# A change to a kernel

A Trainium2 kernel in raw Bass. Each change is traced through the code before it is run; then its result is given, and at the end why.

## The inputs

The reference program's inputs, by name, type and shape:

~~~text
x: float32 [6250, 128]
src: int32 [100000]
dst: int32 [100000]
edge_attr_16: float32 [100000, 16]
edge_type_8: int32 [100000]
edge_weight1: float32 [100000, 1]
L0_gnn_W_l: float32 [128, 128]
L0_gnn_b_l: float32 [128]
L0_gnn_W_r: float32 [128, 128]
L1_gnn_weight: float32 [8, 128, 128]
L1_gnn_bias: float32 [128]
L2_gnn_W: float32 [5, 256, 256]
L2_gnn_w_ih: float32 [768, 256]
L2_gnn_w_hh: float32 [768, 256]
L2_gnn_b_ih: float32 [768]
L2_gnn_b_hh: float32 [768]
L2_gnn_l0_w: float32 [256, 384]
L2_gnn_l0_b: float32 [256]
L2_gnn_l1_w: float32 [128, 256]
L2_gnn_l1_b: float32 [128]
L3_gnn_eW1: float32 [272, 128]
L3_gnn_eb1: float32 [128]
L3_gnn_eW2: float32 [128, 128]
L3_gnn_eb2: float32 [128]
L3_gnn_nW1: float32 [256, 128]
L3_gnn_nb1: float32 [128]
L3_gnn_nW2: float32 [128, 128]
L3_gnn_nb2: float32 [128]
~~~

## The kernel

This version passes the check below. Parts that the changes do not touch are left out, as marked.

~~~python
from contextlib import ExitStack
import concourse.bass as bass
from concourse import mybir
F32 = mybir.dt.float32
I32 = mybir.dt.int32
ALU = mybir.AluOpType
ACT = mybir.ActivationFunctionType
AX = mybir.AxisListType
D = 128
LANES = 125
TILES = 50
NODES = LANES * TILES
PAIRS = TILES // 2
# ... lines 14 to 17 left out
SLOT = 128
# ... lines 19 to 25 left out
HALF = 4
GROUP = 16
RING = 32
CHUNKS = -(-((EDGES + TILES * (SLOT - 1)) // SLOT) // RING) * RING
TURNS = CHUNKS // RING
# ... lines 31 to 36 left out
CREDIT = 8
# ... lines 38 to 46 left out
STATE = 2 * D
GATES = 3 * STATE
# ... lines 49 to 51 left out
    def __init__(self, eng, sem, start=0):
        self.eng, self.sem, self.done = eng, sem, start
# ... lines 54 to 59 left out
        self.count, self.unroll, self.before, self.after = count, unroll, before, after
# ... lines 61 to 74 left out
    def wait(self, eng, sem, i, off, per=1):
# ... lines 76 to 82 left out
    def sem(name):
        made.append(nc.alloc_semaphore(name))
        return made[-1]
# ... lines 86 to 95 left out
        x2=dram("x2", (NODES, D)),
        rel=dram("rel", (NODES * RELS, D)),
        state=[dram("state0", (NODES, STATE)), dram("state1", (NODES, STATE))],
# ... lines 99 to 103 left out
        sem = semaphores(nc, c)
# ... lines 105 to 126 left out
def sort_edges(nc, K, T, scattered, src, dst, edge_attr, edge_type, edge_weight):
    with ExitStack() as c:
        def sb(name, shape, dt=F32):
            return c.enter_context(nc.sbuf_tensor(name, shape, dt))
        sem = semaphores(nc, c)
        L, C = SLOT, COLS
        FIVE = 5
# ... lines 134 to 139 left out
        spare_i, spare, off_tile = sb("spare_i", [L, C], I32), sb("spare", [L, C]), sb("off_tile", [L, C])
        bucket = sb("bucket", [L, C])
        lane = [sb("dst_lane", [L, C]), sb("src_lane", [L, C])]
        row = [sb("dst_row", [L, C]), sb("src_row", [L, C])]
# ... lines 144 to 155 left out
        first, end, last = sb("first", [128, TILES]), sb("end", [128, TILES]), sb("last", [128, TILES])
# ... lines 157 to 166 left out
        cleared, keys_in, rest_in, attr_in = sem("cleared"), sem("keys_in"), sem("rest_in"), sem("attr_in")
# ... lines 168 to 175 left out
        passed, issued = sem("passed"), sem("issued")
# ... lines 177 to 413 left out
    return bass.RuntimeValue.of_register_unchecked(eng.to_reg(value)).with_bounds(min_val=low, max_val=high)
class Turn:
    def __init__(self, eng, rnd, i, rounds=1):
        self.eng, self.i = eng, i
        self.first = i if isinstance(i, int) else None
        total = rounds * (TURNS + 2)
        turn, two, pair = rnd * TURNS + i, rnd * TILES + 2 * i, rnd * PAIRS + i
        if not isinstance(turn, int):
            turn, two, pair = (held(eng, v, 0, k * total) for v, k in ((turn, 1), (two, 2), (pair, 1)))
        self.turn, self.two, self.pair = turn, two, pair
    def chunks(self, more=0):
        return self.first is None or self.first * RING + more < CHUNKS
    def has(self, b, back=0):
        return self.first is None or 0 <= 2 * self.first + b - LAG - back < TILES
    def place(self, b, back=0):
        return self.two + (b - LAG - back)
    def place_in_round(self, b, back=0):
        return 2 * self.i + (b - LAG - back)
    def half(self, h):
        return self.turn * (2 * GROUP // HALF) + h
    def chunk(self, r):
        return self.turn * RING + r
    def column(self, r, n):
        return bass.ds(self.i * RING + r, n)
def turns(eng, rnd, body, rounds=1):
# ... lines 439 to 449 left out
PE, DVE, ACTE, SPE = (mybir.EngineType.PE, mybir.EngineType.DVE, mybir.EngineType.Activation, mybir.EngineType.SP)
def columns_of_places(nc, eng, kind, K, turn, b, table="slot_col1", high=(TILES - 1) * SLOT):
    now, back = turn.has(b), turn.has(b, 1)
# ... lines 453 to 462 left out
        def sem(n):
            return make(f"{name}_{n}")
# ... lines 465 to 468 left out
        self.added = sem("added")
# ... lines 470 to 492 left out
class Late:
    def __init__(self, K, T, loaded, done):
        self.K, self.T, self.loaded, self.done = K, T, loaded, done
        self.read, self.at = 0, 0
    def load(self, sp, n):
        if self.read > 0:
            sp.wait_ge(self.done, 16 * self.read)
        sp.dma_start(self.K["late_rec"][:, 0:n, :].rearrange("p c w -> p (c w)"),
                     self.T["late"][:, self.read * REC2:(self.read + n) * REC2]).then_inc(self.loaded, 16)
        self.read += n
    def scatter(self, pool, n, nth):
        pool.wait_ge(self.loaded, 16 * nth)
        for c in range(n):
            pool.indirect_dma_start(
                out=self.T["slots2"],
# ... lines 508 to 514 stand in the diff
    else:
        pe.wait_ge(scaled, turn.half(h + 1))
    pe.wait_ge(S.added, turn.chunk((h - 1) * HALF) + CREDIT)
    for k in range(HALF):
# ... lines 519 to 530 stand in the diff
                      K["rec"][:, cols, 1:2].to_broadcast([128, HALF, LANES]), ALU.is_equal).then_inc(S.onehot, 1)
def build_first(dve, K, S):
    for q in range(AHEAD):
        build_onehots(dve, K, S, q, slice(q * HALF, (q + 1) * HALF))
def add_half(nc, dve, K, S, prod, turn, h, added_to):
    cols = numbers_of(nc, dve, DVE, K["chunk_col1"], turn.i * RING + h * HALF, HALF, (TILES - 1) * SLOT)
    dve.wait_ge(S.summed, turn.half(h + 1) + CREDIT)
    for k in range(HALF):
        dve.wait_ge(S.added, turn.chunk(h * HALF + k) + CREDIT)
        into, of = added_to(cols[k], prod[h % 2 * 2 + k // 2][:, k % 2 * STATE:k % 2 * STATE + STATE])
# ... lines 541 to 544 left out
    def sb(n, shape, dt=F32):
        return c.enter_context(nc.sbuf_tensor(f"{name}_{n}", shape, dt))
    make = semaphores(nc, c)
    def sem(n):
        return make(f"{name}_{n}")
    def bank(n):
        return c.enter_context(nc.psum_tensor(f"{name}_{n}", [128, 512], F32))
# ... lines 552 to 560 left out
        self.passed = sem("moment_passed")
    def moments(self, dve, y, n):
        step = Steps(dve, self.moment_step, n)
# ... lines 564 to 571 left out
        step = Steps(dve, self.scale_step, n)
# ... lines 573 to 575 left out
def layer0(nc, K, T, late, x, w_l, b_l, w_r, rel_weight):
    c, sb, sem, bank = phase(nc, "l0")
    with c:
# ... lines 579 to 581 left out
        xs, x1 = sb("xs", [LANES, D]), sb("x1", [LANES, D])
# ... lines 583 to 587 left out
        prod = [bank(f"prod{q}") for q in range(4)]
        trs, out_ps, rel_ps = bank("trs"), bank("out_ps"), [bank(f"rel_ps{q}") for q in range(2)]
        both_ps, x1t_ps = trs[:, 0:2 * SLOT].rearrange("p (k n) -> p k n", k=2), trs[:, 2 * SLOT:3 * SLOT]
        S = GatherSems(sem, "g")
        loaded, ones_set, zeroed = sem("loaded"), sem("ones_set"), sem("zeroed")
        mean_step, mean_ok, sum_step, square_ok, length_ok = (
            sem(n) for n in ("mean_step", "mean_ok", "sum_step", "square_ok", "length_ok"))
        cleared, xs_ok, o_ok, x1_kept = sem("cleared"), sem("xs_ok"), sem("o_ok"), sem("x1_kept")
        both_ps_ok, both_ok, out_ok, length_step, y_ok, x1_ok = (
            sem(n) for n in ("both_ps_ok", "both_ok", "out_ok", "length_step", "y_ok", "x1_ok"))
        x1t_ps_ok, x1t_ok, rel_ps_ok, rel_ok, stored = (
            sem(n) for n in ("x1t_ps_ok", "x1t_ok", "rel_ps_ok", "rel_ok", "stored"))
        block = c.enter_context(nc.Block())
        agg, state = K["agg"], K["state"]
        ahalves = halves_of(agg)
        FIRST = D // 2 + 1
        def sums(col, n=FIRST):
# ... lines 605 to 635 left out
        def _(pe):
            pe.sem_inc(S.summed, CREDIT)
            pe.wait_ge(ones_set, 2)
            def body(turn):
                for b in range(2):
                    now, back = columns_of_places(nc, pe, PE, K, turn, b)
                    for n in range(4):
# ... lines 643 to 661 left out
                        if n == 2 and now is not None:
                            pe.wait_ge(both_ok, turn.place(b) + 1)
                            pe.matmul(out_ps[0:LANES, 0:D], both_t[:, 0, 0:LANES], wl[:], start=True, stop=False)
                            pe.matmul(out_ps[0:LANES, 0:D], both_t[:, 1, 0:LANES], wr[:], start=False, stop=False)
# ... lines 666 to 672 stand in the diff
            def body(turn):
                for b in range(2):
                    now, back = columns_of_places(nc, act, ACTE, K, turn, b)
# ... lines 676 to 748 left out
class GatedWeights:
    def __init__(self, sb, sem, bank, K, w_ih, w_hh, b_ih, b_hh, l0_w, l1_w):
        self.K, self.biases = K, (b_ih, b_hh)
        self.plan = (("w_ih", w_ih, K["w_ih_t"]), ("w_hh", w_hh, K["w_hh_t"]), ("l0_w", l0_w, K["l0_t"]),
                     ("l1_w", l1_w, K["l1_t"]))
        self.raw, self.jobs = [], []
        for name, w, t in self.plan:
# ... lines 756 to 758 left out
            else:
                raw = sb(name, [128, rows, w.shape[1]])[:]
            self.raw.append(raw)
            for k in range(cols):
                for q in range(0, rows, 4):
# ... lines 764 to 778 stand in the diff
            if n >= 2:
                pe.wait_ge(self.tr_used, n - 1)
            for j, block in enumerate(blocks):
                last = pe.transpose(self.tr[n % 2][:, j * 128:(j + 1) * 128], block, self.K["ident"][:])
            last.then_inc(self.tr_ok, 1)
    def keep(self, act):
        for n, (blocks, dst) in enumerate(self.jobs):
            act.wait_ge(self.tr_ok, n + 1)
# ... lines 787 to 795 stand in the diff
        bias_all = sb("bias_all", [LANES, D])
        y, x2 = sb("y", [LANES, D]), sb("x2", [LANES, 2, D])
# ... lines 798 to 809 stand in the diff
            return agg[0:LANES, bass.ds(col, D)]
        @block.sync
        def _(sp):
            sp.dma_start(bias_all[:], bias.rearrange("(a f) -> a f", a=1).to_broadcast([LANES, D]))\
                .then_inc(loaded, 16)
# ... lines 815 to 841 left out
        def _(pe):
            pe.sem_inc(S.summed, CREDIT)
# ... lines 844 to 857 stand in the diff
        def _(act):
# ... lines 859 to 865 left out
            def body(turn):
                for b in range(2):
                    now, _ = columns_of_places(nc, act, ACTE, K, turn, b)
                    for n in range(4):
# ... lines 870 to 872 left out
                        if n == 1 and now is not None:
                            norm.deviation(act, K, turn.place(b))
# ... lines 875 to 882 stand in the diff
        @block.vector
        def _(dve):
            def body(turn):
                for b in range(2):
                    now, _ = columns_of_places(nc, dve, DVE, K, turn, b)
                    for n in range(4):
# ... lines 889 to 898 left out
                        if n == 1 and now is not None:
# ... lines 900 to 902 left out
                            norm.scaled(dve, x2[:, odd, :], y[:], turn.place(b)).then_inc(x2_ok, 1)
            dve.memset(zero_rows[:], 0.0).then_inc(zeros_made, 1)
            dve.sem_inc(S.added, CREDIT)
            build_first(dve, K, S)
            dve.wait_ge(loaded, 16)
            turns(dve, 0, body)
            gated.add_biases(dve)
# ... lines 910 to 951 stand in the diff
                sp.dma_start(b0[:], l0_b.rearrange("(q p) -> p q", p=128)).then_inc(loaded, 16)
            sp.dma_start(b1[:], l1_b.rearrange("(a f) -> a f", a=1).to_broadcast([LANES, D])).then_inc(loaded, 16)
            for k in range(2):
                sp.dma_start(w_edge[:, k, :], e_w1[k * D:(k + 1) * D, :]).then_inc(loaded, 16)
            sp.dma_start(b_edge[:], e_b1.rearrange("(a f) -> a f", a=1)).then_inc(loaded, 16)
            x2_rows, col_rows = (T[n].rearrange("(p t) f -> p t f", p=LANES) for n in ("x2", "xcol"))
            def weight(rnd):
                if rnd > 0:
                    sp.wait_ge(wt_ok, rnd)
                sp.dma_start(raw[:], w[rnd].rearrange("(s p) m -> p s m", p=128)).then_inc(raw_in, 16)
            weight(0)
            for rnd in range(LAST):
                into = T["state"][(rnd + 1) % 2].rearrange("(p t) w -> p t w", p=LANES)
                def body(turn):
                    for b in range(2):
# ... lines 967 to 973 stand in the diff
                late.load(sp, LATE_ROUND)
                turns(sp, rnd, body, rounds)
            def last_body(turn):
                for b in range(2):
                    odd = (b + 1) % 2
                    if turn.has(b, -1):
# ... lines 980 to 983 left out
                        sp.dma_start(xs[:, even, :], x2_rows[:, bass.ds(tile, 1), :].rearrange("p t f -> p (t f)"))\
                            .then_inc(xs_in[even], 16)
                    if turn.has(b, 1):
                        even = 1 - odd
                        tile = numbers_of(nc, sp, SPE, K["slot_tile1"], turn.place_in_round(b, 1), 1, TILES - 1)[0]
                        sp.wait_ge(proj_ok, turn.place_in_round(b, 1) + 1)
# ... lines 990 to 995 stand in the diff
        @block.gpsimd
        def _(pool):
            for rnd in range(rounds):
                table = T["state"][rnd % 2]
                if rnd > 0:
                    for q in range(2):
                        pool.wait_ge(stored[q], rnd * STORED + 16)
                gather_rows(pool, K, S, table, STATE, rnd)
# ... lines 1004 to 1016 stand in the diff
                    for m in range(2):
                        last = pe.transpose(rest[:, (m * 2 + s) * 128:(m * 2 + s + 1) * 128],
                                            raw[:, s, m * 128:(m + 1) * 128], K["ident"][:])
                last.then_inc(tr_ok, 1)
                pe.wait_ge(wt_ok, rnd + 1)
                for s in range(2):
                    for h in range(2):
                        for m in range(2):
                            last = pe.matmul(combined[2 * s + h][:, 0:GATES // 2], wt[:, m, s * 128:(s + 1) * 128],
                                             K["w_ih_t"][:, m, h * GATES // 2:(h + 1) * GATES // 2],
                                             start=(m == 0), stop=(m == 1))
# ... lines 1028 to 1043 stand in the diff
                    for b in range(2):
# ... lines 1045 to 1059 stand in the diff
                round_of(rnd)
            combine(LAST)
            def last_body(turn):
                for b in range(2):
                    now, back = columns_of_places(nc, pe, PE, K, turn, b)
# ... lines 1065 to 1083 stand in the diff
                            pe.matmul(proj_ps[0:LANES, 0, :], v, w_edge[:, 0, :], start=True, stop=False)
                            pe.matmul(proj_ps[0:LANES, 0, :], K["ones"][0:1, 0:LANES], b_edge[:],
# ... lines 1086 to 1116 stand in the diff
                        last = act.copy(w_comb[:, s, h * GATES // 2:(h + 1) * GATES // 2],
                                        combined[2 * s + h][:, 0:GATES // 2])
                last.then_inc(comb_ok, 1)
# ... lines 1120 to 1140 stand in the diff
                        now, _ = columns_of_places(nc, act, ACTE, K, turn, b)
                        odd = (b + 1) % 2
                        for n in range(4):
                            stage_next(act, K, S, 0, turn, 4 * b + n)
# ... lines 1145 to 1154 stand in the diff
            def last_body(turn):
                for b in range(2):
                    now, back = columns_of_places(nc, act, ACTE, K, turn, b)
                    odd = (b + 1) % 2
# ... lines 1159 to 1216 stand in the diff
                    for n in range(4):
                        if turn.chunks():
                            add_half(nc, dve, K, S, prod, turn, 4 * b + n, into)
                        if now is not None:
                            gate(turn, n, b, now)
            dve.sem_inc(S.added, CREDIT)
# ... lines 1223 to 1225 left out
            with dve.Fori(0, LAST) as rnd:
                turns(dve, rnd, body, rounds)
                dve.wait_ge(cleared, rnd * TILES + TILES)
            def last_body(turn):
                for b in range(2):
                    now, _ = columns_of_places(nc, dve, DVE, K, turn, b)
                    odd = (b + 1) % 2
# ... lines 1233 to 1250 stand in the diff
    with c:
        HALVES = CHUNKS // HALF
        W = HALF * D
# ... lines 1254 to 1263 left out
        pre1, hid, hid_t = sb("pre1", [128, W]), sb("hid", [128, 2, W]), sb("hid_t", [D, 2, HALF * SLOT])
# ... lines 1265 to 1269 left out
        onehot_ps, slots_ps, hid_ps, hid_t_ps, msg_ps, sum_ps = (
            bank(n) for n in ("onehot_ps", "slots_ps", "hid_ps", "hid_t_ps", "msg_ps", "sum_ps"))
        loaded, zeroed = sem("loaded"), sem("zeroed")
        slots_in = [sem(f"slots_in{q}") for q in range(DEEP)]
        idx_ok, issued, onehot_ok = sem("idx_ok"), sem("issued"), sem("onehot_ok")
        tr_ps_ok, tr_ok = sem("tr_ps_ok"), sem("tr_ok")
        hid_ps_ok, pre1_ok, hid_ok = sem("hid_ps_ok"), sem("pre1_ok"), sem("hid_ok")
        hid_t_ps_ok, hid_t_ok = sem("hid_t_ps_ok"), sem("hid_t_ok")
        msg_ps_ok, pre2_ok, msg_ok = sem("msg_ps_ok"), sem("pre2_ok"), sem("msg_ok")
        sum_ok, added = sem("sum_ok"), sem("added")
        hidn_ps_ok, hidn_ok, yn_ps_ok, y_step = sem("hidn_ps_ok"), sem("hidn_ok"), sem("yn_ps_ok"), sem("y_step")
        x4_ok, stored = sem("x4_ok"), [sem("stored0"), sem("stored1")]
# ... lines 1282 to 1284 left out
        sums = K["state"]
        line = Pipeline(HALVES, DEEP, LEAD, 4 * NODE_LAG - 1)
        number, exists, wait_half, run = line.number, line.exists, line.wait, line.run
        def place(i, off, n, back=0):
            k = off // 4 - NODE_LAG - back
            if off % 4 != n or (i is None and not 0 <= k < TILES):
                return None
            return k if i is None else i * (DEEP // 4) + k
# ... lines 1293 to 1424 left out
            def step(i, off):
                if exists(i, off + 3):
                    q = (off + 3) % FETCH
                    wait_slots(act, i, off + 3)
                    wait_half(act, pre1_ok, i, off - 1)
                    act.copy(idx[:, q * HALF:(q + 1) * HALF], slots[:, (off + 3) % DEEP, :, 0]).then_inc(idx_ok, 1)
                if exists(i, off + 1):
                    b = (off + 1) % 2
                    wait_half(act, tr_ps_ok, i, off + 1)
                    wait_half(act, hid_ps_ok, i, off - 1)
                    act.copy(onehot_t[:, b, :], onehot_ps[0:LANES, :])
                    act.copy(slots_t[:, b, :], slots_ps[0:HALF * REC2, 0:SLOT]).then_inc(tr_ok, 1)
                if exists(i, off - 1):
                    wait_half(act, hid_t_ps_ok, i, off - 1)
                    wait_half(act, msg_ps_ok, i, off - 3)
                    act.copy(hid_t[:, (off - 1) % 2, :], hid_t_ps[:]).then_inc(hid_t_ok, 1)
                if exists(i, off):
                    wait_half(act, pre1_ok, i, off)
                    wait_half(act, hid_t_ps_ok, i, off - 2)
                    act.activation(hid[:, off % 2, :], pre1[:], ACT.Silu).then_inc(hid_ok, 1)
                if exists(i, off - 2):
                    wait_half(act, pre2_ok, i, off - 2)
                    wait_half(act, sum_ok, i, off - 4)
                    act.activation(msg[:, off % 2, :], pre2[:], ACT.Silu).then_inc(msg_ok, 1)
                k = place(i, off, 0, 1)
                if k is not None:
                    norm.deviation(act, K, k)
                k = place(i, off, 1)
                if k is not None:
                    act.wait_ge(hidn_ps_ok, k + 1)
                    if i is not None or k > 0:
                        act.wait_ge(yn_ps_ok, k)
                    act.activation(hidn[:, 0:LANES], hidn_ps[:, 0:LANES], ACT.Silu, bias=b1n[:]).then_inc(hidn_ok, 1)
# ... lines 1458 to 1512 left out
def gnn(nc, x, src, dst, edge_attr_16, edge_type_8, edge_weight1, L0_gnn_W_l, L0_gnn_b_l, L0_gnn_W_r,
# ... lines 1514 to 1516 left out
    with ExitStack() as c:
        K = {}
# ... lines 1519 to 1535 left out
        with ExitStack() as g:
            def scoped(*specs):
                for name, shape, *dt in specs:
                    K[name] = g.enter_context(nc.sbuf_tensor(name, shape, *(dt or [F32])))
# ... lines 1540 to 1546 stand in the diff
        edge_mlp(nc, K, T, late, sems("edge_row_in", FETCH), L3_gnn_eW1, L3_gnn_eW2, L3_gnn_eb2,
# ... lines 1548 to 1571 left out
~~~

## The check

Each version is built for the chip and then run in the instruction-level simulator with its race detector on. The run must end, and the outputs must be finite and agree with the reference within bounds. A version can fail by a data race, a semaphore race, a deadlock, NaN or inf, wrong values, a read of memory that it has not written, or a refusal by the build. The simulator fills memory that was never written with NaN and refuses most reads of bytes that still belong to an earlier tile.

## Change 1, to the kernel above

~~~diff
--- before.py
+++ after.py
@@ -508,7 +508,7 @@
                 out_offset=bass.IndirectOffsetOnAxis(ap=self.K["late_row"][:, self.at + c:self.at + c + 1], axis=0),
                 in_=self.K["late_rec"][:, c, :], in_offset=None).then_inc(self.done, 16)
         self.at += n
-def sum_half(pe, K, S, prod, turn, h, width, by_row, scaled=None):
+def sum_half(pe, K, S, prod, turn, h, width, scaled=None):
     pe.wait_ge(S.onehot, turn.half(h + 1))
     if scaled is None:
         pe.wait_ge(S.row_in[h], turn.turn * (16 * HALF) + 16 * HALF)
@@ -519,12 +519,7 @@
         r = h * HALF + k
         p = prod[h % 2 * 2 + k // 2][:, k % 2 * STATE:k % 2 * STATE + STATE]
         oh = K["onehot"][:, h % ONEHOTS, k, :]
-        if by_row:
-            last = pe.matmul(p[0:LANES, 0:width], oh, K["rows"][:, r, 0:width], start=True, stop=True)
-        else:
-            for s in range(2):
-                last = pe.matmul(p[:, s * SLOT:s * SLOT + LANES], K["rows"][:, r, s * D:(s + 1) * D], oh,
-                                 start=True, stop=True)
+        last = pe.matmul(p[0:LANES, 0:width], oh, K["rows"][:, r, 0:width], start=True, stop=True)
     last.then_inc(S.summed, 1)
 def build_onehots(dve, K, S, q, cols):
     dve.tensor_tensor(K["onehot"][:, q], K["iota_row"][:, None, 0:LANES].to_broadcast([128, HALF, LANES]),
@@ -666,7 +661,7 @@
                             pe.matmul(out_ps[0:LANES, 0:D], K["ones"][0:1, 0:LANES], bl[:], start=False, stop=True)\
                                 .then_inc(out_ok, 1)
                         if turn.chunks():
-                            sum_half(pe, K, S, prod, turn, 4 * b + n, D + 2, True)
+                            sum_half(pe, K, S, prod, turn, 4 * b + n, D + 2)
             turns(pe, 0, body)
         @block.scalar
         def _(act):
@@ -764,15 +759,15 @@
                     n = min(4, rows - q)
                     self.jobs.append(([raw[:, q + j, k * 128:(k + 1) * 128] for j in range(n)],
                                       t[:, k, q * 128:(q + n) * 128]))
-        self.b_raw = [sb("b_ih", [128, 6]), sb("b_hh", [128, 6])]
+        spare = K["rows"][0:1, :, D:STATE]
+        self.b_raw = [spare[:, k * (GATES // D):(k + 1) * (GATES // D), :] for k in range(2)]
         self.tr = [bank("tr0"), bank("tr1")]
         self.loaded, self.tr_ok, self.tr_used = sem("w_loaded"), sem("w_tr_ok"), sem("w_tr_used")
     def load(self, nc, sp):
         for (name, w, t), r in zip(self.plan, self.raw):
             sp.dma_start(r, w.rearrange("(q p) k -> p q k", p=128)).then_inc(self.loaded, 16)
-        with nc.allow_non_contiguous_dma(reason="a few biases by partition"):
-            for b, r in zip(self.biases, self.b_raw):
-                sp.dma_start(r[:], b.rearrange("(q p) -> p q", p=128)).then_inc(self.loaded, 16)
+        for b, r in zip(self.biases, self.b_raw):
+            sp.dma_start(r, b.rearrange("(a q f) -> a q f", a=1, f=D)).then_inc(self.loaded, 16)
     def transpose(self, pe):
         pe.wait_ge(self.loaded, 16 * 6)
         for n, (blocks, _) in enumerate(self.jobs):
@@ -787,9 +782,11 @@
             act.copy(dst, self.tr[n % 2][:, 0:len(blocks) * 128]).then_inc(self.tr_used, 1)
     def add_biases(self, dve):
         dve.wait_ge(self.loaded, 16 * 6)
-        dve.tensor_tensor(self.K["b_rz"][:], self.b_raw[0][:, 0:4], self.b_raw[1][:, 0:4], ALU.add)
-        dve.tensor_copy(self.K["b_n"][:, 0, :], self.b_raw[0][:, 4:6])
-        dve.tensor_copy(self.K["b_n"][:, 1, :], self.b_raw[1][:, 4:6])
+        rz, n = 2 * STATE // D, GATES // D
+        row = self.K["b_row"][:].rearrange("a (q f) -> a q f", f=D)
+        dve.tensor_tensor(row[:, 0:rz, :], self.b_raw[0][:, 0:rz, :], self.b_raw[1][:, 0:rz, :], ALU.add)
+        dve.tensor_copy(row[:, rz:n, :], self.b_raw[0][:, rz:n, :])
+        dve.tensor_copy(row[:, n:n + STATE // D, :], self.b_raw[1][:, rz:n, :])
 def layer1(nc, K, T, late, bias, w_ih, w_hh, b_ih, b_hh, l0_w, l1_w):
     c, sb, sem, bank = phase(nc, "l1")
     with c:
@@ -798,12 +795,11 @@
         zero_rows = sb("zero_rows", [LANES, TILES // 5, D])
         norm = Norm(sb, sem)
         prod = [bank(f"prod{q}") for q in range(4)]
-        tr = bank("tr")
         S = GatherSems(sem, "g")
         gated = GatedWeights(sb, sem, bank, K, w_ih, w_hh, b_ih, b_hh, l0_w, l1_w)
         loaded, zeros_made, zeroed, scaled = sem("loaded"), sem("zeros_made"), sem("zeroed"), sem("scaled")
         sum_step, y_ok, cleared = sem("sum_step"), sem("y_ok"), sem("cleared")
-        x2_ok, tr_ok, kept, stored = sem("x2_ok"), sem("tr_ok"), sem("kept"), [sem("stored0"), sem("stored1")]
+        x2_ok, kept, stored = sem("x2_ok"), sem("kept"), [sem("stored0"), sem("stored1")]
         block = c.enter_context(nc.Block())
         agg, state = K["agg"], K["state"]
         def sums(col):
@@ -844,14 +840,8 @@
             def body(turn):
                 for b in range(2):
                     for n in range(4):
-                        if n == 2 and turn.has(b):
-                            pe.wait_ge(x2_ok, turn.place(b) + 1)
-                            if turn.has(b, 1):
-                                pe.wait_ge(kept, turn.place(b))
-                            pe.transpose(tr[:, 0:LANES], x2[:, (b + 1) % 2, :], K["ident"][0:LANES, 0:LANES])\
-                                .then_inc(tr_ok, 1)
                         if turn.chunks():
-                            sum_half(pe, K, S, prod, turn, 4 * b + n, D, True, scaled=scaled)
+                            sum_half(pe, K, S, prod, turn, 4 * b + n, D, scaled=scaled)
             gated.transpose(pe)
             turns(pe, 0, body)
         @block.scalar
@@ -875,8 +865,8 @@
                             act.copy(sums(now), K["zeros"][0:LANES, 0:D])
                             act.copy(state[:, bass.ds(now + WIDE, SLOT)], K["zeros"][:, 0:SLOT]).then_inc(cleared, 1)
                         if n == 2 and now is not None:
-                            act.wait_ge(tr_ok, turn.place(b) + 1)
-                            act.copy(state[:, bass.ds(now, LANES)], tr[:, 0:LANES]).then_inc(kept, 1)
+                            act.wait_ge(x2_ok, turn.place(b) + 1)
+                            act.copy(state[0:LANES, bass.ds(now, D)], x2[:, (b + 1) % 2, :]).then_inc(kept, 1)
             stage_first(act, K, S, 2, 0)
             gated.keep(act)
             turns(act, 0, body)
@@ -910,42 +900,48 @@
 def layer2(nc, K, T, late, w, l0_b, l1_b, e_w1, e_b1, rounds):
     c, sb, sem, bank = phase(nc, "l2")
     with c:
-        raw, wt = sb("w_raw", [128, 2, STATE]), sb("w_t", [128, 2, STATE])
-        gr, gz, u, ng, dd, new = (sb(n, [128, 2, SLOT]) for n in ("gr", "gz", "u", "ng", "dd", "new"))
+        raw, vt = sb("w_raw", [128, 2, STATE]), sb("vt", [128, 4, SLOT])
+        wt = vt[:].rearrange("p (m s) n -> p m (s n)", m=2)
+        gates_rz, u, dd = (sb(n, [LANES, w_]) for n, w_ in (("rz", 2 * STATE), ("u", STATE), ("dd", STATE)))
+        ng, v_rows = u, gates_rz
         row = sb("row", [LANES, 2, STATE])
         b0, b1 = sb("b0", [128, 2]), sb("b1", [LANES, D])
         w_edge, b_edge = sb("w_edge", [D, 2, D]), sb("b_edge", [1, D])
-        xs, xt, hid = sb("xs", [LANES, 2, D]), sb("xt", [D, SLOT]), sb("hid", [D, 2, SLOT])
+        last_t, hid = sb("last_t", [D, 3, SLOT]), sb("hid", [D, 2, SLOT])
         y, x3, x3t = sb("y", [LANES, D]), sb("x3", [LANES, 2, D]), sb("x3t", [D, SLOT])
-        colrow = sb("colrow", [LANES, 2, D])
+        xs, colrow = (raw[0:LANES, k, :].rearrange("p (q f) -> p q f", q=2) for k in range(2))
         norm = Norm(sb, sem)
         prod = [bank(f"prod{q}") for q in range(4)]
-        rh, nz, trs, rest = bank("rh"), bank("nz"), bank("trs"), bank("rest")
+        rz_ps, nn_ps, trs, rest = bank("rz_ps"), bank("nn_ps"), bank("trs"), bank("rest")
         S = GatherSems(sem, "g")
         raw_in, tr_ok, wt_ok, prod_ok, comb_ok = (
             sem(n) for n in ("w_raw_in", "w_tr_ok", "w_t_ok", "w_prod_ok", "w_comb_ok"))
-        rh_ps, nz_ps = sem("rh_ps"), sem("nz_ps")
-        r_ok, z_ok, u_step, u_ok, n_ok = sem("r_ok"), sem("z_ok"), sem("u_step"), sem("u_ok"), sem("n_ok")
+        passed = sem("added_passed")
+        v_ok, vt_ps_ok, vt_ok, rz_ps_ok, nn_ps_ok = sem("v_ok"), sem("vt_ps_ok"), sem("vt_ok"), sem("rz_ps_ok"), sem("nn_ps_ok")
+        rz_ok, u_step, u_ok, n_ok = sem("rz_ok"), sem("u_step"), sem("u_ok"), sem("n_ok")
         new_step, new_ok, kept, cleared = sem("new_step"), sem("new_ok"), sem("kept"), sem("cleared")
-        rows_ps_ok, row_ok, stored = sem("rows_ps_ok"), sem("row_ok"), [sem("stored0"), sem("stored1")]
+        stored = [sem("stored0"), sem("stored1")]
         loaded, xs_in = sem("loaded"), [sem("xs_in0"), sem("xs_in1")]
-        xt_ps_ok, xt_ok, hid_ps_ok, hid_ok, y_ps_ok, y_step = (
-            sem(n) for n in ("xt_ps_ok", "xt_ok", "hid_ps_ok", "hid_ok", "y_ps_ok", "y_step"))
+        last_ps_ok, last_ok, hid_ps_ok, hid_ok, y_ps_ok, y_step = (
+            sem(n) for n in ("last_ps_ok", "last_ok", "hid_ps_ok", "hid_ok", "y_ps_ok", "y_step"))
         x3_ok, x3t_ps_ok, x3t_ok, proj_ps_ok, proj_ok = (
             sem(n) for n in ("x3_ok", "x3t_ps_ok", "x3t_ok", "proj_ps_ok", "proj_ok"))
         x3_kept, col_out = sem("x3_kept"), [sem("col_out0"), sem("col_out1")]
         block = c.enter_context(nc.Block())
         state, agg = halves_of(K["state"]), halves_of(K["agg"])
-        w_comb, w_hh = K["w_comb"], K["w_hh_t"]
-        r_b, h_b, n_b, z_b = (b[:, k * STATE:(k + 1) * STATE].rearrange("p (s n) -> p s n", s=2)
-                              for b, k in ((rh, 0), (rh, 1), (nz, 0), (nz, 1)))
-        xt_ps, x3t_ps, y_ps = (trs[:, k * SLOT:(k + 1) * SLOT] for k in range(3))
+        w_comb, w_hh, b_row = K["w_comb"], K["w_hh_t"], K["b_row"]
+        RZ = 2 * STATE
+        vt_ps = trs[:].rearrange("p (k n) -> p k n", k=4)
+        x3t_ps = rest[:, 0:SLOT]
         hid_ps, proj_ps = (rest[:, k * STATE:(k + 1) * STATE].rearrange("p (s n) -> p s n", s=2) for k in range(2))
-        combined = [rh, nz, trs, rest]
+        y_ps = rest[:, STATE:STATE + D]
+        combined = [rz_ps, nn_ps, trs, rest]
         LAST = rounds - 1
         STORED = 16 * PAIRS
-        def nodes(col):
-            return bass.ds(col, LANES)
+        def tile_rows(area, col):
+            return area[0:LANES, :, bass.ds(col, D)]
+        def halved(a):
+            return a.rearrange("p (s n) -> p s n", s=2)
         @block.sync
         def _(sp):
             with nc.allow_non_contiguous_dma(reason="a few biases by partition"):
@@ -967,7 +963,7 @@
                         if turn.has(b):
                             odd = (b + 1) % 2
                             tile = numbers_of(nc, sp, SPE, K["slot_tile1"], turn.place_in_round(b), 1, TILES - 1)[0]
-                            sp.wait_ge(row_ok, turn.place(b) + 1)
+                            sp.wait_ge(new_ok, turn.place(b) + 1)
                             sp.dma_start(into[:, bass.ds(tile, 1), :].rearrange("p t w -> p (t w)"), row[:, odd, :])\
                                 .then_inc(stored[odd], 16)
                 weight(rnd + 1)
@@ -990,6 +986,7 @@
                         sp.dma_start(col_rows[:, bass.ds(tile, 1), :].rearrange("p t f -> p (t f)"),
                                      colrow[:, even, :]).then_inc(col_out[even], 16)
             late.load(sp, LATE_LAST)
+            sp.wait_ge(wt_ok, rounds)
             turns(sp, LAST, last_body, rounds)
             for q in range(2):
                 sp.wait_ge(col_out[q], STORED)
@@ -1004,13 +1001,10 @@
                 late.scatter(pool, LATE_ROUND if rnd < LAST else LATE_LAST, 3 + rnd)
         @block.tensor
         def _(pe):
-            def product(b, gate, pairs):
-                for s in range(2):
-                    out = slice(gate * STATE + s * D, gate * STATE + (s + 1) * D)
-                    for n, (weight, of) in enumerate(pairs):
-                        last = pe.matmul(b[:, s, 0:LANES], weight[:, n % 2, out], of[n % 2],
-                                         start=(n == 0), stop=(n == len(pairs) - 1))
-                return last
+            def product(out, at, width, pairs, bias):
+                for n, (v, weight) in enumerate(pairs):
+                    pe.matmul(out, vt[:, v, 0:LANES], weight[:, v % 2, at:at + width], start=(n == 0), stop=False)
+                return pe.matmul(out, K["ones"][0:1, 0:LANES], b_row[:, bias:bias + width], start=False, stop=True)
             def combine(rnd):
                 pe.wait_ge(raw_in, rnd * 16 + 16)
                 for s in range(2):
@@ -1028,16 +1022,20 @@
                 last.then_inc(prod_ok, 1)
             def gates(turn, n, b, col, rnd):
                 place = turn.place(b)
-                sums, old = [agg[:, k, nodes(col)] for k in range(2)], [state[:, k, nodes(col)] for k in range(2)]
                 if n == 0:
                     if turn.first is not None and turn.place_in_round(b) == 0:
                         pe.wait_ge(comb_ok, rnd + 1)
-                    pe.wait_ge(S.added, turn.chunk(b * GROUP) + CREDIT)
-                    product(r_b, 0, [(w_comb, sums), (w_comb, sums), (w_hh, old), (w_hh, old)])
-                    product(h_b, 2, [(w_hh, old), (w_hh, old)]).then_inc(rh_ps, 1)
+                    pe.wait_ge(v_ok, place + 1)
+                    for k in range(4):
+                        last = pe.transpose(vt_ps[:, k, 0:LANES], v_rows[:, k * D:(k + 1) * D],
+                                            K["ident"][0:LANES, 0:LANES])
+                    last.then_inc(vt_ps_ok, 1)
                 if n == 1:
-                    product(n_b, 2, [(w_comb, sums), (w_comb, sums)])
-                    product(z_b, 1, [(w_comb, sums), (w_comb, sums), (w_hh, old), (w_hh, old)]).then_inc(nz_ps, 1)
+                    pe.wait_ge(vt_ok, place + 1)
+                    product(rz_ps[0:LANES, 0:RZ], 0, RZ, [(0, w_comb), (1, w_comb), (2, w_hh), (3, w_hh)], 0)\
+                        .then_inc(rz_ps_ok, 1)
+                    product(nn_ps[0:LANES, STATE:RZ], RZ, STATE, [(2, w_hh), (3, w_hh)], GATES)
+                    product(nn_ps[0:LANES, 0:STATE], RZ, STATE, [(0, w_comb), (1, w_comb)], RZ).then_inc(nn_ps_ok, 1)
             def round_of(rnd):
                 combine(rnd)
                 def body(turn):
@@ -1045,15 +1043,9 @@
                         now, _ = columns_of_places(nc, pe, PE, K, turn, b)
                         for n in range(4):
                             if turn.chunks():
-                                sum_half(pe, K, S, prod, turn, 4 * b + n, STATE, False)
+                                sum_half(pe, K, S, prod, turn, 4 * b + n, STATE)
                             if now is not None:
                                 gates(turn, n, b, now, rnd)
-                            if n == 3 and now is not None:
-                                pe.wait_ge(new_ok, turn.place(b) + 1)
-                                for s in range(2):
-                                    last = pe.transpose(trs[0:LANES, s * D:(s + 1) * D], new[:, s, 0:LANES],
-                                                        K["ident"][:])
-                                last.then_inc(rows_ps_ok, 1)
                 turns(pe, rnd, body, rounds)
             pe.sem_inc(S.summed, CREDIT)
             with pe.Fori(0, LAST) as rnd:
@@ -1065,19 +1057,34 @@
                     odd = (b + 1) % 2
                     for n in range(4):
                         if turn.chunks():
-                            sum_half(pe, K, S, prod, turn, 4 * b + n, STATE, False)
+                            sum_half(pe, K, S, prod, turn, 4 * b + n, STATE)
                         if n == 0 and back is not None:
+                            pe.wait_ge(last_ok, turn.place_in_round(b, 1) + 1)
+                            for s in range(2):
+                                for k in range(3):
+                                    last = pe.matmul(hid_ps[:, s, 0:LANES], K["l0_t"][:, k, s * 128:(s + 1) * 128],
+                                                     last_t[:, k, 0:LANES], start=(k == 0), stop=(k == 2))
+                            last.then_inc(hid_ps_ok, 1)
+                        if n == 1 and back is not None:
                             pe.wait_ge(hid_ok, turn.place_in_round(b, 1) + 1)
                             for k in range(2):
                                 last = pe.matmul(y_ps[0:LANES, :], hid[:, k, 0:LANES], K["l1_t"][:, k, :],
                                                  start=(k == 0), stop=(k == 1))
                             last.then_inc(y_ps_ok, 1)
-                        if n == 2 and back is not None:
+                        if now is not None:
+                            gates(turn, n, b, now, LAST)
+                        if n == 3 and back is not None:
                             pe.wait_ge(x3_ok, turn.place_in_round(b, 1) + 1)
-                            if now is not None:
-                                pe.wait_ge(xt_ok, turn.place_in_round(b) + 1)
                             pe.transpose(x3t_ps[:, 0:LANES], x3[:, 1 - odd, :], K["ident"][0:LANES, 0:LANES])\
                                 .then_inc(x3t_ps_ok, 1)
+                        if n == 3 and now is not None:
+                            if turn.first == 1:
+                                pe.wait_ge(loaded, 16 * 5)
+                            pe.wait_ge(xs_in[odd], (turn.i + (b - 2)) * 16 + 16)
+                            pe.wait_ge(new_ok, turn.place(b) + 1)
+                            for k, v in enumerate((row[:, odd, 0:D], row[:, odd, D:STATE], xs[:, odd, :])):
+                                last = pe.transpose(vt_ps[:, k, 0:LANES], v, K["ident"][0:LANES, 0:LANES])
+                            last.then_inc(last_ps_ok, 1)
                         if n == 3 and back is not None:
                             pe.wait_ge(x3t_ok, turn.place_in_round(b, 1) + 1)
                             v = x3t[:, 0:LANES]
@@ -1086,31 +1093,12 @@
                                       start=False, stop=True)
                             pe.matmul(proj_ps[0:LANES, 1, :], v, w_edge[:, 1, :], start=True, stop=True)\
                                 .then_inc(proj_ps_ok, 1)
-                        if now is not None:
-                            gates(turn, n, b, now, LAST)
-                        if n == 1 and now is not None:
-                            if turn.first == 1:
-                                pe.wait_ge(loaded, 16 * 5)
-                            if turn.has(b, 1):
-                                pe.wait_ge(y_step, turn.place_in_round(b, 1) * 2 + 1)
-                            pe.wait_ge(xs_in[odd], (turn.i + (b - 2)) * 16 + 16)
-                            pe.transpose(xt_ps[:, 0:LANES], xs[:, odd, :], K["ident"][0:LANES, 0:LANES])\
-                                .then_inc(xt_ps_ok, 1)
-                        if n == 3 and now is not None:
-                            pe.wait_ge(xt_ok, turn.place_in_round(b) + 1)
-                            pe.wait_ge(new_ok, turn.place(b) + 1)
-                            for s in range(2):
-                                for k in range(3):
-                                    v = xt[:, 0:LANES] if k == 2 else new[:, k, 0:LANES]
-                                    last = pe.matmul(hid_ps[:, s, 0:LANES], K["l0_t"][:, k, s * 128:(s + 1) * 128], v,
-                                                     start=(k == 0), stop=(k == 2))
-                            last.then_inc(hid_ps_ok, 1)
             turns(pe, LAST, last_body, rounds)
         @block.scalar
         def _(act):
             def combine(rnd):
                 act.wait_ge(tr_ok, rnd + 1)
-                act.copy(wt[:].rearrange("p m s -> p (m s)"), rest[:]).then_inc(wt_ok, 1)
+                act.copy(vt[:].rearrange("p k n -> p (k n)"), rest[:]).then_inc(wt_ok, 1)
                 act.wait_ge(prod_ok, rnd + 1)
                 for s in range(2):
                     for h in range(2):
@@ -1120,21 +1108,18 @@
             def gate(turn, n, b, col):
                 place = turn.place(b)
                 if n == 0:
-                    act.wait_ge(rh_ps, place + 1)
-                    act.activation(gr[:, 0, 0:LANES], r_b[:, 0, 0:LANES], ACT.Sigmoid, bias=K["b_rz"][:, 0:1])
-                    act.activation(gr[:, 1, 0:LANES], r_b[:, 1, 0:LANES], ACT.Sigmoid, bias=K["b_rz"][:, 1:2])\
-                        .then_inc(r_ok, 1)
+                    act.copy(halved(v_rows[:, STATE:2 * STATE]), tile_rows(state, col))
+                    act.wait_ge(S.added, turn.chunk(b * GROUP) + CREDIT)
+                    act.sem_inc(passed, 1)
+                    act.copy(halved(v_rows[:, 0:STATE]), tile_rows(agg, col)).then_inc(v_ok, 1)
+                    act.wait_ge(vt_ps_ok, place + 1)
+                    act.copy(vt[:, :, 0:LANES], vt_ps[:, :, 0:LANES]).then_inc(vt_ok, 1)
                 if n == 1:
-                    act.wait_ge(nz_ps, place + 1)
-                    act.activation(gz[:, 0, 0:LANES], z_b[:, 0, 0:LANES], ACT.Sigmoid, bias=K["b_rz"][:, 2:3])
-                    act.activation(gz[:, 1, 0:LANES], z_b[:, 1, 0:LANES], ACT.Sigmoid, bias=K["b_rz"][:, 3:4])\
-                        .then_inc(z_ok, 1)
-                    act.copy(agg[:, :, bass.ds(col, SLOT)], K["zeros"][:].rearrange("p (s n) -> p s n", s=2))\
-                        .then_inc(cleared, 1)
+                    act.wait_ge(rz_ps_ok, place + 1)
+                    act.activation(gates_rz[:], rz_ps[0:LANES, 0:RZ], ACT.Sigmoid).then_inc(rz_ok, 1)
+                    act.copy(tile_rows(agg, col), halved(K["zeros"][0:LANES, :])).then_inc(cleared, 1)
                     act.wait_ge(u_ok, place + 1)
-                    act.activation(ng[:, 0, 0:LANES], u[:, 0, 0:LANES], ACT.Tanh, bias=K["b_n"][:, 0, 0:1])
-                    act.activation(ng[:, 1, 0:LANES], u[:, 1, 0:LANES], ACT.Tanh, bias=K["b_n"][:, 0, 1:2])\
-                        .then_inc(n_ok, 1)
+                    act.activation(ng[:], u[:], ACT.Tanh).then_inc(n_ok, 1)
             with act.Fori(0, LAST) as rnd:
                 def body(turn):
                     for b in range(2):
@@ -1145,10 +1130,9 @@
                             if now is not None:
                                 gate(turn, n, b, now)
                             if n == 3 and now is not None:
-                                act.wait_ge(rows_ps_ok, turn.place(b) + 1)
-                                act.wait_ge(stored[odd], (turn.pair + (b - 2)) * 16 + 16)
-                                act.copy(row[:, odd, :], trs[0:LANES, 0:STATE]).then_inc(row_ok, 1)
-                                act.copy(state[:, :, nodes(now)], new[:, :, 0:LANES]).then_inc(kept, 1)
+                                act.wait_ge(new_ok, turn.place(b) + 1)
+                                act.sem_inc(passed, 1)
+                                act.copy(tile_rows(state, now), halved(row[:, odd, :])).then_inc(kept, 1)
                 stage_first(act, K, S, 0, rnd)
                 combine(rnd)
                 turns(act, rnd, body, rounds)
@@ -1159,58 +1143,53 @@
                     for n in range(4):
                         stage_next(act, K, S, 0, turn, 4 * b + n)
                         if n == 0 and back is not None:
+                            act.wait_ge(hid_ps_ok, turn.place_in_round(b, 1) + 1)
+                            for s in range(2):
+                                last = act.activation(hid[:, s, 0:LANES], hid_ps[:, s, 0:LANES], ACT.Relu,
+                                                      bias=b0[:, s:s + 1])
+                            last.then_inc(hid_ok, 1)
+                        if now is not None:
+                            gate(turn, n, b, now)
+                        if n == 2 and back is not None:
                             norm.deviation(act, K, turn.place_in_round(b, 1))
-                        if n == 2 and back is not None:
+                        if n == 3 and back is not None:
                             act.wait_ge(x3t_ps_ok, turn.place_in_round(b, 1) + 1)
                             act.copy(x3t[:, 0:LANES], x3t_ps[:, 0:LANES])
                             act.copy(K["state"][:, bass.ds(back + WIDE, LANES)], x3t_ps[:, 0:LANES]).then_inc(x3t_ok, 1)
                             act.copy(K["agg"][0:LANES, bass.ds(back + WIDE, D)], x3[:, 1 - odd, :]).then_inc(x3_kept, 1)
-                        if n == 1 and now is not None:
-                            act.wait_ge(xt_ps_ok, turn.place_in_round(b) + 1)
-                            act.copy(xt[:, 0:LANES], xt_ps[:, 0:LANES]).then_inc(xt_ok, 1)
-                        if now is not None:
-                            gate(turn, n, b, now)
                         if n == 3 and now is not None:
-                            act.wait_ge(hid_ps_ok, turn.place_in_round(b) + 1)
+                            act.wait_ge(last_ps_ok, turn.place_in_round(b) + 1)
+                            act.copy(last_t[:, :, 0:LANES], vt_ps[:, 0:3, 0:LANES]).then_inc(last_ok, 1)
                         if n == 3 and back is not None:
                             act.wait_ge(proj_ps_ok, turn.place_in_round(b, 1) + 1)
                             act.copy(K["agg"][0:LANES, bass.ds(back, D)], proj_ps[0:LANES, 0, :])
                             if turn.has(b, 3):
                                 act.wait_ge(col_out[1 - odd], (turn.i - 2) * 16)
                             act.copy(colrow[:, 1 - odd, :], proj_ps[0:LANES, 1, :]).then_inc(proj_ok, 1)
-                        if n == 3 and now is not None:
-                            for s in range(2):
-                                last = act.activation(hid[:, s, 0:LANES], hid_ps[:, s, 0:LANES], ACT.Relu,
-                                                      bias=b0[:, s:s + 1])
-                            last.then_inc(hid_ok, 1)
             stage_first(act, K, S, 0, LAST)
             combine(LAST)
             turns(act, LAST, last_body, rounds)
         @block.vector
         def _(dve):
             def into(col, p):
-                return agg[:, :, nodes(col)], p.rearrange("p (s n) -> p s n", s=2)[:, :, 0:LANES]
+                return tile_rows(agg, col), halved(p[0:LANES, :])
             def gate(turn, n, b, col):
                 place = turn.place(b)
-                if n == 0:
-                    dve.wait_ge(r_ok, place + 1)
-                    dve.scalar_tensor_tensor(u[:, 0, 0:LANES], h_b[:, 0, 0:LANES], K["b_n"][:, 1, 0:1],
-                                             gr[:, 0, 0:LANES], ALU.add, ALU.mult)
-                    dve.scalar_tensor_tensor(u[:, 1, 0:LANES], h_b[:, 1, 0:LANES], K["b_n"][:, 1, 1:2],
-                                             gr[:, 1, 0:LANES], ALU.add, ALU.mult).then_inc(u_step, 1)
+                odd = (b + 1) % 2
                 if n == 1:
-                    dve.wait_ge(z_ok, place + 1)
+                    dve.wait_ge(rz_ok, place + 1)
+                    dve.wait_ge(nn_ps_ok, place + 1)
+                    dve.tensor_tensor(u[:], nn_ps[0:LANES, STATE:RZ], gates_rz[:, 0:STATE], ALU.mult)\
+                        .then_inc(u_step, 1)
                     dve.wait_ge(u_step, place + 1)
-                    dve.tensor_tensor(u[:, :, 0:LANES], u[:, :, 0:LANES], n_b[:, :, 0:LANES], ALU.add)\
-                        .then_inc(u_ok, 1)
+                    dve.tensor_tensor(u[:], u[:], nn_ps[0:LANES, 0:STATE], ALU.add).then_inc(u_ok, 1)
                 if n == 2:
-                    old = state[:, :, nodes(col)]
                     step = Steps(dve, new_step, place * 2)
                     dve.wait_ge(n_ok, place + 1)
-                    step(dve.tensor_tensor(dd[:, :, 0:LANES], old, ng[:, :, 0:LANES], ALU.subtract))
-                    step(dve.tensor_tensor(dd[:, :, 0:LANES], dd[:, :, 0:LANES], gz[:, :, 0:LANES], ALU.mult))
-                    dve.tensor_tensor(new[:, :, 0:LANES], dd[:, :, 0:LANES], ng[:, :, 0:LANES], ALU.add)\
-                        .then_inc(new_ok, 1)
+                    step(dve.tensor_tensor(halved(dd[:]), tile_rows(state, col), halved(ng[:]), ALU.subtract))
+                    step(dve.tensor_tensor(dd[:], dd[:], gates_rz[:, STATE:RZ], ALU.mult))
+                    dve.wait_ge(stored[odd], (turn.pair + (b - 2)) * 16 + 16)
+                    dve.tensor_tensor(row[:, odd, :], dd[:], ng[:], ALU.add).then_inc(new_ok, 1)
             def body(turn):
                 for b in range(2):
                     now, _ = columns_of_places(nc, dve, DVE, K, turn, b)
@@ -1233,18 +1212,18 @@
                     for n in range(4):
                         if turn.chunks():
                             add_half(nc, dve, K, S, prod, turn, 4 * b + n, into)
-                        if n == 0 and turn.has(b, 1):
+                        if n == 1 and turn.has(b, 1):
                             step = Steps(dve, y_step, turn.place_in_round(b, 1) * 2)
                             dve.wait_ge(y_ps_ok, turn.place_in_round(b, 1) + 1)
                             step(dve.tensor_tensor(y[:], y_ps[0:LANES, :], b1[:], ALU.add))
                             step(dve.scalar_tensor_tensor(y[:], y[:], 0.0, xs[:, 1 - odd, :], ALU.max, ALU.add))
                             norm.moments(dve, y[:], turn.place_in_round(b, 1))
-                        if n == 1 and turn.has(b, 1):
+                        if now is not None:
+                            gate(turn, n, b, now)
+                        if n == 2 and turn.has(b, 1):
                             if turn.has(b, 3):
                                 dve.wait_ge(x3_kept, turn.place_in_round(b, 2))
                             norm.scaled(dve, x3[:, 1 - odd, :], y[:], turn.place_in_round(b, 1)).then_inc(x3_ok, 1)
-                        if now is not None:
-                            gate(turn, n, b, now)
             turns(dve, LAST, last_body, rounds)
 def edge_mlp(nc, K, T, late, row_in, e_w1, e_w2, e_b2, n_w1, n_b1, n_w2, n_b2, out):
     c, sb, sem, bank = phase(nc, "l3")
@@ -1540,7 +1519,7 @@
             scoped(("onehot", [128, ONEHOTS, HALF, LANES]), ("rows", [128, RING, STATE]), ("idx", [128, RING], I32))
             layer0(nc, K, T, late, x, L0_gnn_W_l, L0_gnn_b_l, L0_gnn_W_r, L1_gnn_weight)
             scoped(("w_ih_t", [128, 2, GATES]), ("w_hh_t", [128, 2, GATES]), ("w_comb", [128, 2, GATES]),
-                   ("l0_t", [128, 3, 256]), ("l1_t", [128, 2, D]), ("b_rz", [128, 4]), ("b_n", [128, 2, 2]))
+                   ("l0_t", [128, 3, 256]), ("l1_t", [128, 2, D]), ("b_row", [1, GATES + STATE]))
             layer1(nc, K, T, late, L1_gnn_bias, L2_gnn_w_ih, L2_gnn_w_hh, L2_gnn_b_ih, L2_gnn_b_hh, L2_gnn_l0_w,
                    L2_gnn_l1_w)
             layer2(nc, K, T, late, L2_gnn_W, L2_gnn_l0_b, L2_gnn_l1_b, L3_gnn_eW1, L3_gnn_eb1, L2_gnn_W.shape[0])
~~~

### Trace

1. Hunks in order.
- `sum_half` loses `by_row`; all layers now write `p[0:LANES, 0:width]` in `prod`.
- `GatedWeights.b_raw` becomes two views of `K["rows"][0:1, :, D:STATE]`, and `add_biases` fills `K["b_row"]`.
- `layer1` drops bank `tr` and `tr_ok`; ACT copies `x2` straight into `state`.
- `layer2` buffers: `wt` views `vt`, `v_rows` is `gates_rz`, `ng` is `u`, and `xs` and `colrow` lie in `raw`. Banks are `rz_ps`, `nn_ps`, `trs` and `rest`.
- SP: the state store waits `new_ok`, and `wait_ge(wt_ok, rounds)` is new.
- PE: `product` and `gates` use transposed rows plus a bias matmul; the last body is reordered.
- ACT: `gate` builds `v_rows`. The wait on `stored[odd]` leaves ACT's `body`.
- DVE: `gate` writes `row[:, odd, :]` itself and waits on `stored[odd]`.
- `b_row` is [1, 1024] and replaces `b_rz` and `b_n`.

2. Biases. GATES//D = 6, so the views cover ring rows 0..5 and 6..11, columns 128..255. Layer 1 sums with width D and does not read those columns; its gather width is left out. `row[:, 0:4]` holds both rz biases added, `4:6` the n part of `b_ih`, `6:8` that of `b_hh`. `product(..., RZ)` reads 512..767 and `product(..., GATES)` reads 768..1023. These match. DVE waits for 96 on `loaded`, which covers six DMAs.

3. Layer 1. `x2_ok` at place + 1 precedes the copy of `x2[:, (b+1)%2, :]`, whose shape is [125, 128]. The guard for rewriting `x2` behind its stores is in left-out lines 900 to 902. Partitions 125..127 of `state` go unwritten, and `tile_rows` reads 0:LANES only, so they are not needed.

4. Gate arithmetic and operands. `vt` slots 0,1 are agg and 2,3 are state; `v % 2` picks the K half. `rz_ps[0:125, 0:512]` fills one 2 KiB bank. In `nn_ps` the second group's start clears bits, not data, and the first group is already finished (Trainium skill, PSUM page). DVE's `u = nn_ps * r` has one PSUM input. The arithmetic is tanh(ni + r*hn), then (old - n)*z + n, as before.

5. Aliases. Does ACT rewrite `v_rows` while DVE still reads z? In the round body ACT waits `new_ok` at n == 3 before the next place. In the last body it waits `last_ps_ok`, which PE posts after its own wait on `new_ok`. Both close. `u` is rewritten only after `rz_ok` of the next place, behind the same chain. For `raw`, SP waits `wt_ok >= rounds`, posted after `tr_ok` of the last combine, so `xs` may land there.

6. Bank `rest` in the last body. `hid_ps` is columns 0..255, `proj_ps` 256..511, `x3t_ps` and `y_ps` inside them. ACT at n == 3 does `last_t` with `.then_inc(last_ok, 1)` and only then waits `proj_ps_ok` and copies `proj_ps`. PE at the next n == 0 waits `last_ok` and writes `hid_ps`. What orders that write behind ACT's reads of `proj_ps`? `sum_half` waits on onehot, `row_in` and `added`; none visibly comes from the `proj_ps` copies. Columns are disjoint but the bank and quadrants are shared, and the skill's PSUM page makes that a collision when simultaneous. The old code had ACT wait `hid_ps_ok` before reading `proj_ps`. `stage_next` is unseen. Between the two stand four matmuls of `sum_half`, so real overlap depends on timing. This is a possible fault.

7. The moved wait. DVE's `gate`, n == 2: `dve.wait_ge(stored[odd], (turn.pair + (b - 2)) * 16 + 16)`. `gate` is called from both `body` and `last_body`. The removed ACT wait stood only in `body`. Who raises `stored` in the last round?

8. Numbers. The wait `xs_in[odd] >= (turn.i + (b-2))*16 + 16` must be 16 for the first tile of each parity, which gives (i=1, b=1) and (i=2, b=0); with `turn.first == 1` for the first place, LAG is 3. Places: 0 at (1,1), 1 at (2,0), 2 at (2,1). Per parity a round has PAIRS = 25 stores, so STORED = 400. The pool's `rnd * STORED + 16` says the semaphore starts with a credit of 16, from a left-out line.

9. First round, place 0: pair = 1, wait (1-1)*16+16 = 16, met by the credit. Place 2: wait 32, met after place 0's store posts 16. A middle place works the same way: the k-th of a parity needs k - 1 stores plus the credit. Place 48 needs 24*16+16 = 400, posted by the 24th store plus credit. Round bodies are sound, because SP stores after `new_ok`.

10. Last round. `stored` stands at LAST*400 + 16. Place 0: pair = LAST*25 + 1, wait LAST*400 + 16, met. Place 1 (i=2, b=0): `stored[1]` likewise needs LAST*400 + 16, met. Place 2 (i=2, b=1): wait (LAST*25 + 2 - 1)*16 + 16 = LAST*400 + 32. The state store with `.then_inc(stored[odd], 16)` is in SP's round `body`. SP's `last_body` loads `xs` on `xs_in` and stores `colrow` on `col_out`. Lines 980 to 983 are left out, but they precede the `xs` load under `turn.has(b, -1)`; none of what SP's last body stores goes to `T["state"]`, and the closing drain waits only `col_out`.

11. Consequence. DVE stops at place 2, n == 2, before `new_ok`. PE then waits `new_ok` at n == 3, ACT waits `last_ps_ok`, and SP waits `proj_ok`. Nothing else releases `stored[0]`, on any schedule.

12. Remaining places. `row` reuse in the last round would be safe without the store, since PE has read it. `cleared` still counts one per tile, 50 per round. `passed` is only incremented in printed lines, so it blocks nothing.

13. Weighing. The `stored` wait in the last round is short by 16 at its third place on every schedule. The `rest` bank overlap is reachable slightly earlier, at place 2, n == 0, but only if ACT's copies lag behind PE's four matmuls or if the detector flags unordered disjoint columns of one bank. The certain fault ranks first, so the forecast is a hang, with a race as the runner-up.

Verdict before the run: it deadlocks (chance of passing: 4 in 100).

### Result

The version failed with a data race.

~~~text
PsumBankConflict: PSUM bank conflict (core 0): Activation READ(l2_rest) and the earlier PE WRITE(l2_rest) both use PSUM bank 7, partitions 0-31, and nothing orders them: the earlier instruction is PE instruction #8626 and engine Activation is only synchronized with PE instructions through #8616.
Prior Instruction I-11990 :  PE Matmult out=[dt.float32@l2_rest_set+128:[[512, 128], [1, 125]]] in=[dt.float32@l2_last_t_set+256:[[384, 128], [1, 125]], dt.float32@l0_t_set+640:[[768, 128], [1, 128]]] start_tensor_calc=False stop_tensor_calc=True tile_size=(128, 128) tile_position=(0, 0)  update:S[l2_hid_ps_ok]++1
Current Instruction I-13007 : ACT TensorCopy out=[dt.float32@agg_set:R[Activation_tmp_13010][[12800, 125], [1, 128]]] in=[dt.float32@l2_rest_set+256:[[512, 125], [1, 128]]] 
~~~

## Trying a fix

Step 6 found it: I-11990 is PE #8626, the final hid_ps matmul (l2_rest+128); I-13007 is ACT's proj_ps copy (l2_rest+256), synchronized only through #8616. PE needs the previous place's proj_ok. The stall of steps 7, 10 and 11 is mended too: the stored wait returns to round bodies.

~~~diff
--- before.py
+++ after.py
@@ -1061,4 +1061,6 @@
                         if n == 0 and back is not None:
                             pe.wait_ge(last_ok, turn.place_in_round(b, 1) + 1)
+                            if turn.has(b, 2):
+                                pe.wait_ge(proj_ok, turn.place_in_round(b, 1))
                             for s in range(2):
                                 for k in range(3):
@@ -1189,5 +1191,4 @@
                     step(dve.tensor_tensor(halved(dd[:]), tile_rows(state, col), halved(ng[:]), ALU.subtract))
                     step(dve.tensor_tensor(dd[:], dd[:], gates_rz[:, STATE:RZ], ALU.mult))
-                    dve.wait_ge(stored[odd], (turn.pair + (b - 2)) * 16 + 16)
                     dve.tensor_tensor(row[:, odd, :], dd[:], ng[:], ALU.add).then_inc(new_ok, 1)
             def body(turn):
@@ -1198,4 +1199,6 @@
                             add_half(nc, dve, K, S, prod, turn, 4 * b + n, into)
                         if now is not None:
+                            if n == 2:
+                                dve.wait_ge(stored[(b + 1) % 2], (turn.pair + (b - 2)) * 16 + 16)
                             gate(turn, n, b, now)
             dve.sem_inc(S.added, CREDIT)
~~~

For place q, proj_ok >= q covers the copies of place q - 1, posted one step earlier, so no cycle arises. In the last round, the first rewrites of row follow the old stores through the pool's stored wait, row_in and summed; later ones follow PE's reads through last_ps_ok and n_ok. Main risk: the unseen waits before xs reloads, or a fault past the third place that the early stop hid. A pass is likely. Chance of passing: 80 in 100.

The patched version passed the check.

The run confirms both mends together, though not on a chip. It does not prove the second alone, because the stall was never reached. The `proj_ok` wait cures the race and gives up only an overlap that the shared bank forbids. Moving the `stored` wait keeps the rest of the change. The forecast's path through `row_in` rests on the left-out body of `gather_rows`, so that ordering is only likely.

## Why change 1 failed

The deciding rule is that of the Trainium skill's PSUM page, "PSUM — Partial Sum Buffer": two engines must be kept apart per bank and quadrant, whatever the columns. Before the change PE wrote `hid_ps` directly behind the projection, ACT waited for `hid_ps_ok` before reading `proj_ps`, and it posted `hid_ok` after those reads. A chip is exposed too: simultaneous access raises `PSUM_COLLISION` and corrupts reads. Whether the streams really meet depends on timing, and was not run.

The trace in hindsight. Step 6 found the exact pair, then called it "a possible fault" because "real overlap depends on timing". Step 13 ranked it below the hang for the same reason. Four matmuls in between are not separation: the check needs an ordering wait, and step 6 had already shown that none is printed.

The trace's own numbers settled the order. The first unordered write comes at place 2, `n == 0`, while the missing store would stop DVE at place 2, `n == 2`. The race is met first.

The second fault's counts, in steps 7 to 10, are right as far as the printed increments go, but no run showed that hang. Step 11 names two later waits than the first ones met. With DVE stopped in `gate` at place 2, `n == 2`, it has not yet posted `x3_ok` for place 1. PE would therefore stop at its `x3_ok` wait at `n == 3`, before it reaches `new_ok`, and ACT would stop at `x3t_ps_ok`, before `last_ps_ok`. The predicted hang is the same. The patched version does not have it, since DVE waits for `stored` only in the round bodies, where SP makes the stores.

To carry over. When PSUM views are regrouped into one bank and matmuls move across a loop step, check that each PE write is ordered against the other engines' accesses to the same bank and quadrants, whatever the columns. The order may come from a direct wait or through a chain of waits. Rank an access pair with no ordering wait by where it is first met, without discounting it for likely timing.
